# A change to a kernel

A Trainium2 kernel in raw Bass. Each change is traced through the code before it is run; then its result is given, and at the end why.

## The inputs

From the reference program:

~~~python
kernel_name = 'mk_sandwich_d1_jaxref_r4_401f01'
_drawn_inputs = setup_inputs
def setup_inputs(seed: int=0):
    np.random.seed(seed)
    _w = jnp.asarray
    def _L0_attn_setup():
        import jax, jax.numpy as jnp
        import numpy as np
        EMBED_DIM = 256
        NUM_HEADS = 16
        HEAD_DIM = EMBED_DIM // NUM_HEADS
        BATCH = 2
        SEQ = 512
        key = jax.random.key(seed)
        ks = jax.random.split(key, 9)
        f16 = jnp.float16
        def w(k):
            return (jax.random.normal(k, (EMBED_DIM, EMBED_DIM), dtype=jnp.float32) * 0.02).astype(f16)
        def b(k):
            return (jax.random.normal(k, (EMBED_DIM,), dtype=jnp.float32) * 0.02).astype(f16)
        hidden = (jax.random.normal(ks[0], (BATCH, SEQ, EMBED_DIM), dtype=jnp.float32) * 0.5).astype(f16)
        return {'hidden_states': hidden, 'wq': w(ks[1]), 'bq': b(ks[2]), 'wk': w(ks[3]), 'bk': b(ks[4]), 'wv': w(ks[5]), 'bv': b(ks[6]), 'wo': w(ks[7]), 'bo': b(ks[8])}
    _L0_attn_in = _L0_attn_setup()
    def _L0_ffn_setup():
        import jax, jax.numpy as jnp
        import numpy as np
        D, F, E, K = (256, 688, 8, 2)
        key = jax.random.key(seed)
        k0, k1, k2, k3, k4 = jax.random.split(key, 5)
        s = 0.02
        x = jax.random.normal(k0, (2, 128, D), jnp.float32)
        Ws = jax.random.normal(k1, (D, E), jnp.float32) * s
        bs = jnp.zeros((E,), jnp.float32)
        Wg = jax.random.normal(k2, (E, D, F), jnp.float32) * s
        Wu = jax.random.normal(k3, (E, D, F), jnp.float32) * s
        Wd = jax.random.normal(k4, (E, F, D), jnp.float32) * s
        return {'x': x, 'Ws': Ws, 'bs': bs, 'Wg': Wg, 'Wu': Wu, 'Wd': Wd}
    _L0_ffn_in = _L0_ffn_setup()
    _d = {'L0_attn_hidden_states': _L0_attn_in['hidden_states'], 'L0_attn_wq': _L0_attn_in['wq'], 'L0_attn_bq': _L0_attn_in['bq'], 'L0_attn_wk': _L0_attn_in['wk'], 'L0_attn_bk': _L0_attn_in['bk'], 'L0_attn_wv': _L0_attn_in['wv'], 'L0_attn_bv': _L0_attn_in['bv'], 'L0_attn_wo': _L0_attn_in['wo'], 'L0_attn_bo': _L0_attn_in['bo'], 'L0_ffn_Ws': _L0_ffn_in['Ws'], 'L0_ffn_bs': _L0_ffn_in['bs'], 'L0_ffn_Wg': _L0_ffn_in['Wg'], 'L0_ffn_Wu': _L0_ffn_in['Wu'], 'L0_ffn_Wd': _L0_ffn_in['Wd']}
    _x0 = _d['L0_attn_hidden_states']
    _d['L0_attn_hidden_states'] = jax.random.normal(jax.random.fold_in(jax.random.key(seed), 1), (8, 512, 256), dtype=_x0.dtype)
    del _x0
    return _d
def setup_inputs(seed=0):
    import zlib
    import numpy as np
    out = dict(_drawn_inputs(seed))
    spreads = {'L0_ffn_bs': (0.0, 0.1)}
    factors = {}
    for name, (base, spread) in spreads.items():
        noise = np.random.default_rng([zlib.crc32(name.encode()), seed]).standard_normal(out[name].shape)
        drawn = base * np.exp(spread * noise) if base else spread * noise
        out[name] = jnp.asarray(drawn.astype(out[name].dtype))
    for name, factor in factors.items():
        out[name] = (out[name] * factor).astype(out[name].dtype)
    return out
~~~

## The kernel

This version passes the check below. Parts that the changes do not touch are left out, as marked.

~~~python
from contextlib import ExitStack
import concourse.bass as bass
from concourse import mybir
ALU = mybir.AluOpType
ACT = mybir.ActivationFunctionType
AX = mybir.AxisListType
F32 = mybir.dt.float32
F16 = mybir.dt.float16
BF16 = mybir.dt.bfloat16
U32 = mybir.dt.uint32
P = 128
B, T, D = 8, 512, 256
H, HD = 16, 16
KD = D // P
# ... lines 15 to 17 left out
E, F = 8, 688
FC = -(-F // P)
FR = F - (FC - 1) * P
# ... lines 21 to 25 left out
def width(key_tiles):
# ... lines 27 to 31 left out
TS = 2 * P
# ... lines 33 to 38 left out
GU_UP = (FC - 1) * P
GU_LAST = 2 * GU_UP
GU = GU_LAST + P // 2 + FR
# ... lines 42 to 44 left out
WSCALE = 256.0
HSCALE = 64.0
MASK = -10000.0
INV_SCALE = float(HD) ** 0.5
def hold(eng, sem, value, spare):
    eng.wait_ge(sem, value)
    eng.sem_inc(spare, 1)
class Chain:
    def __init__(self, eng, sem, spare):
        self.eng, self.sem, self.spare, self.base, self.n = eng, sem, spare, 0, 0
    def link(self, ins):
        ins.then_inc(self.sem, 1)
        self.n += 1
        hold(self.eng, self.sem, self.base + self.n, self.spare)
    def mark(self, ins):
        ins.then_inc(self.sem, 1)
        self.n += 1
    def settle(self):
        hold(self.eng, self.sem, self.base + self.n, self.spare)
    def rebase(self, base):
        self.base, self.n = base, 0
def build(nc, x, wq, wk, wv, wo, bq, bk, bv, bo, ws, bs, wg, wu, wd, out):
# ... lines 67 to 70 left out
    with outer:
        def sb(stack, name, shape, dt):
            return stack.enter_context(nc.sbuf_tensor(name, shape, dt))
        def sem(name):
            return outer.enter_context(nc.semaphore(name))
        spare = sem("spare")
        bank = [outer.enter_context(nc.psum_tensor(f"bank{i}", [P, 512], F32)) for i in range(8)]
# ... lines 78 to 82 left out
            "rows": sb(outer, "rows", [P, QT, TOP, W // 2], F32),
            "scattered": sem("scattered"),
            "fill": sb(outer, "fill", [P, E], F32),
            "first": sb(outer, "first", [P, E], F32),
        }
        attention(nc, sb, sem, spare, bank, keep, x, wq, wk, wv, wo, bq, bk, bv, bo, ws, bs, wg, wu, wd,
                  x1_dram, xs_dram)
        experts(nc, sb, sem, spare, bank, keep, xs_dram, ys_dram)
        combine(nc, sb, sem, spare, keep, x1_dram, ys_dram, out)
# ... lines 92 to 100 left out
def attention(nc, sb, sem, spare, bank, keep, x, wq, wk, wv, wo, bq, bk, bv, bo, ws, bs, wg, wu, wd,
# ... lines 102 to 105 left out
    stack = ExitStack()
    with stack:
# ... lines 108 to 122 left out
        before = sb(stack, "before", [P, P], F16)
# ... lines 124 to 142 left out
        x1 = sb(stack, "x1", [P, QT, D], F16)
        stats = sb(stack, "stats", [P, QT, 6], F32)
        mv = sb(stack, "mv", [P, QT, 2], F16)
        veps = sb(stack, "veps", [P, QT], F16)
        std = sb(stack, "std", [P, QT], F16)
        cen = sb(stack, "cen", [P, QT, D], F16)
        rstd = sb(stack, "rstd", [P, QT], F32)
# ... lines 150 to 156 left out
        both = sb(stack, "both", [P, QT, E], F16)
# ... lines 158 to 183 left out
        var_ready = sem("var_ready")
        veps_ready = sem("veps_ready")
        std_ready = sem("std_ready")
# ... lines 187 to 244 left out
        def places(b, which, part):
            if which == 1:
                return ((keep["wd"][part][:, bass.ds(b * (FC * D), FC * D)], st_d[:, :]),)
            dst = keep["gu"][part][:, bass.ds(b * (KD * GU), KD * GU)].rearrange("p (k c) -> p k c", k=KD)
# ... lines 249 to 253 left out
        with nc.Block() as block:
            @block.sync
            def _(sp):
                def load_x(dst, b, signal):
                    sp.dma_start(dst[:, :, :], x_v[b, :, :, :]).then_inc(signal, 16)
# ... lines 259 to 261 left out
                def load_d(e):
                    sp.dma_start(st_d[:, 0:(FC - 1) * D].rearrange("p (c d) -> p c d", c=FC - 1),
                                 wd[e, 0:(FC - 1) * P, :].rearrange("(c p) d -> p c d", p=P)).then_inc(d_in, 16)
                    sp.dma_start(st_d[0:FR, (FC - 1) * D:FC * D], wd[e, (FC - 1) * P:F, :]).then_inc(d_in, 16)
                def batch(b, first, in_last, more_x):
                    hold(sp, lo_ready, 3 * b + 1, spare)
                    load_gu(wu, b, u_in)
                    if not first:
                        hold(sp, x1_ready, b, spare)
                        sp.dma_start(x1_v[b - 1, :, :, :], x1[:, :, :]).then_inc(x1_out, 16)
# ... lines 272 to 280 left out
                sp.sem_inc(x1_out, 16)
                load_x(x_sb, 0, x_in)
                for dst, src in ((wq_sb[:, :, :, :], wq), (wk_sb[:, :, :, :], wk), (wv_sb[:, :, :], wv),
# ... lines 284 to 288 left out
                    sp.dma_start(dst, src).then_inc(w_in, 16)
# ... lines 290 to 303 left out
                sp.dma_start(x1_v[B - 1, :, :, :], x1[:, :, :]).then_inc(x1_out, 16)
# ... lines 305 to 307 left out
            def _(pool):
                gp = nc.gpsimd
# ... lines 310 to 318 left out
                pool.sem_inc(ids_ready, 1)
# ... lines 320 to 343 left out
                def rsqrt(n):
                    hold(pool, var_ready, n + 1, spare)
                    gp.tensor_scalar(veps[:, :], mv[:, :, 1], LN_EPS16, None, ALU.add).then_inc(veps_ready, 1)
                    pool.wait_ge(veps_ready, n + 1)
                    gp.tensor_tensor(std[:, :], veps[:, :], power[:, 0, :], ALU.pow).then_inc(std_ready, 1)
                    pool.wait_ge(std_ready, n + 1)
                    gp.tensor_tensor(rstd[:, :], std[:, :], power[:, 1, :], ALU.pow).then_inc(rstd_ready, 1)
                def scale_stage(b, which):
                    stage, n, count = (st_gu, st_d, st_gu)[which], (KD * F, FC * D, KD * F)[which], 3 * b + which
                    pool.wait_ge(hi_ready, count + 1)
                    gp.tensor_tensor(stage[:, :], stage[:, :], wscale[:, 0:1].broadcast_to([P, n]),
                                     ALU.mult).then_inc(mul_ready, 1)
# ... lines 356 to 371 left out
                def batch(b, first, in_last, scattering):
                    for g in range(G):
                        for c in range(CUTS):
# ... lines 375 to 389 left out
                            if at == (2, 0):
                                if scattering:
                                    pool.wait_ge(keep["scattered"], 16 * TOP * QT * (b - 1))
                                    pool.sem_inc(xn2_free, 1)
# ... lines 394 to 402 left out
                pool.sem_inc(xn2_free, 1)
# ... lines 404 to 414 left out
                pool.sem_inc(xn2_free, 1)
                rsqrt(3 * B - 1)
            @block.scalar
            def _(act):
                sc = nc.scalar
                act.wait_ge(w_in, 16 * 10)
                sc.activation(bq_sb[:, :], bq16[:, :], ACT.Copy).then_inc(bias_ready, 1)
                sc.activation(bk_sb[:, :], bk16[:, :], ACT.Copy).then_inc(bias_ready, 1)
                act.wait_ge(bias_ready, 2)
                m16 = M16.rearrange("p (k t) -> p k t", k=KD)
                def take_xnT(b):
                    act.wait_ge(xnT_mm, b + 1)
                    sc.activation(xnT[:, :, :], m16, ACT.Copy).then_inc(xnT_ready, 1)
                def take_q(use, g):
                    act.wait_ge(q_mm, use + 1)
                    sc.activation(qT[:, g, :], Q_BANK[:, :], ACT.Identity, bias=bq_sb[:, g:g + 1]).then_inc(q_out, 1)
                def take_k(grp, g):
                    act.wait_ge(k_mm, grp + 1)
                    sc.activation(kT[:, g, :], K_BANK[:, :], ACT.Identity, bias=bk_sb[:, g:g + 1]).then_inc(k_out, 1)
                def take_q_max(use, g):
                    act.wait_ge(q_mm, use + 1)
                    sc.activation(qT[:, g, :], Q_BANK[:, :], ACT.Copy).then_inc(q_out, 1)
                def part(b, which):
# ... lines 438 to 442 left out
                def take_attT(b):
                    act.wait_ge(attT_mm, b + 1)
                    sc.activation(attT[:, :, :], m16, ACT.Copy).then_inc(attT_out, 1)
                def take_xn2T(b):
                    act.wait_ge(xn2T_mm, b + 1)
                    sc.activation(attT[:, :, :], m16, ACT.Copy).then_inc(xn2T_out, 1)
                def copy_rows(b):
                    act.wait_ge(xn2_ready, b + 1)
                    sc.activation(rows16[:, :, 1, 0:D], xn2, ACT.Copy).then_inc(copy_ready, 1)
                def weight(b):
                    act.wait_ge(dif_ready, b + 1)
                    sc.activation(e1[:, :], dif[:, :], ACT.Exp).then_inc(e1_ready, 1)
                def batch(b, first, in_last):
                    for g in range(G):
                        grp = G * b + g
                        for i, (j, tiles) in enumerate(FILLS):
# ... lines 459 to 461 left out
                            sc.activation(pT[:, lo:hi], ST_BANK[i % 2][:, 0:hi - lo], ACT.Exp,
                                          scale=1.0 / INV_SCALE).then_inc(p_ready, 1)
# ... lines 464 to 496 left out
            def _(dve):
# ... lines 498 to 500 left out
                v.memset(st_d[:, (FC - 1) * D:FC * D], 0.0).then_inc(zero_ready, 1)
# ... lines 502 to 511 left out
                def norm_moments(n):
# ... lines 513 to 515 left out
                    last.then_inc(var_ready, 1)
                def norm_centre(src, n):
                    dve.wait_ge(var_ready, n + 1)
# ... lines 519 to 537 left out
                def maxima(grp, g, i):
# ... lines 539 to 541 left out
                    for qt in tiles:
                        n = P * (qt + 1)
                        last = v.tensor_tensor_reduce(
                            out=unused[:, i % 2, at:at + n], in0=S_BANK[i % 2][:, at:at + n], in1=mask[:, T - n:T],
                            scale=-1.0, scalar=3.0e38, op0=ALU.add, op1=ALU.min,
# ... lines 547 to 558 left out
                def take_y(b, half):
                    dve.wait_ge(y_mm, 2 * b + half + 1)
# ... lines 561 to 568 left out
                def add_x(b):
# ... lines 570 to 572 left out
                    v.tensor_tensor(x1[:, :, :], xr_sb[:, :, :], y[:, :, :], ALU.add).then_inc(x1_ready, 1)
# ... lines 574 to 601 left out
                def route(b, at):
                    if at == 0:
                        dve.wait_ge(logit_mm, b + 1)
                        v.tensor_tensor(logit[:, :, :], LOGITS, bs_sb[:, :].unsqueeze(1).broadcast_to([P, QT, E]),
                                        ALU.add).then_inc(logit_out, 1)
# ... lines 607 to 611 left out
                    elif at == 2:
                        ch.settle()
                        v.tensor_tensor(dif[:, :], top[:, :, 1], top[:, :, 0], ALU.subtract).then_inc(dif_ready, 1)
# ... lines 615 to 630 left out
                def slots(b, at):
# ... lines 632 to 637 left out
                    elif at == 1:
                        ch.settle()
                        v.tensor_tensor(keep["fill"][:, :], keep["fill"][:, :], TOTAL, ALU.add).then_inc(rank_out, 1)
# ... lines 641 to 653 left out
                        v.tensor_copy(keep["rows"][:, :, :, :].bitcast(U32)[:, :, :, D // 2], ids[:, :, :])
                        v.tensor_copy(keep["rows"][:, :, :, D // 2 + 1], wts[:, :, :]
                                      ).then_inc(slot_ready, 1)
# ... lines 657 to 730 left out
            def _(pe):
                mm = nc.tensor.matmul
# ... lines 733 to 742 left out
                def project_k(g):
                    for k in range(KD):
                        last = mm(K_BANK[:, :], wk_sb[:, k, g, :], xnT[:, k, :], start=(k == 0), stop=(k == KD - 1))
                    last.then_inc(k_mm, 1)
                def project_v(g):
                    for t in range(QT):
                        for k in range(KD):
                            last = mm(M_BANK[:, 64 * t:64 * (t + 1)], xnT[:, k, P * t:P * (t + 1)],
                                      wv_sb[:, k, 64 * g:64 * (g + 1)], start=(k == 0), stop=(k == KD - 1))
                    last.then_inc(v_mm, 1)
                def scores_qk(g, i):
                    (j, tiles), at = S_FILLS[i], 0
                    for qt in tiles:
                        n = P * (qt + 1)
                        last = mm(S_BANK[i % 2][:, at:at + n], qT[32 * j:32 * j + 32, g, P * qt:P * (qt + 1)],
# ... lines 758 to 760 left out
                def scores_kq(g, i):
                    (j, tiles), at = FILLS[i], 0
                    for kt in tiles:
                        n = T - P * kt
                        last = mm(ST_BANK[i % 2][:, at:at + n], kT[32 * j:32 * j + 32, g, P * kt:P * (kt + 1)],
# ... lines 766 to 768 left out
                def add_maxima(g):
                    mm(Q_BANK[:, :], ident[:, :], qT[:, g, :], start=True, stop=False)
                    for t in range(QT):
                        last = mm(Q_BANK[:, P * t:P * (t + 1)], nmax[:, g % 2, t, :], ident[:, :],
                                  start=False, stop=(t == QT - 1))
                    last.then_inc(q_mm, 1)
                def values(grp, g, i):
# ... lines 776 to 778 left out
                    for kt in tiles:
                        for qt in range(kt, QT):
                            at = P_COL[kt, j] + P * (qt - kt)
                            last = mm(OUT[:, qt, j, 0:HD + 1], pT[:, at:at + P], va[:, g, kt, j, :],
                                      start=(i == 0 and qt == 0), stop=(i == NF - 1 and qt == QT - 1))
                    last.then_inc(pv_mm, 1)
                def project_out(b):
                    pe.wait_ge(attT_out, b + 1)
                    for t in range(QT):
                        for k in range(KD):
                            last = mm((Q_BANK, K_BANK)[t // 2][:, D * (t % 2):D * (t % 2 + 1)],
# ... lines 790 to 793 left out
                def logits(b):
                    pe.wait_ge(xn2T_out, b + 1)
                    for t in range(QT):
                        for s in range(3 * KD):
                            last = mm(LOGITS[:, t, :], attT[:, s // 3, P * t:P * (t + 1)], ws_part[:, s // 3, s % 3, :],
                                      start=(s == 0), stop=(s == 3 * KD - 1))
                    last.then_inc(logit_mm, 1)
                def ranks(b):
                    pe.wait_ge(both_ready, b + 1)
                    for t in range(QT):
                        for s in range(t + 1):
                            mm(RANKS[:, t, :], (before if s == t else ones)[:, :], both[:, s, :],
                               start=(s == 0), stop=(s == t))
                    for s in range(QT):
                        last = mm(TOTAL, ones[:, :], both[:, s, :], start=(s == 0), stop=(s == QT - 1))
                    last.then_inc(rank_mm, 1)
                def batch(b, first, in_last):
                    for g in range(G):
# ... lines 812 to 816 left out
                        for i in range(NF):
# ... lines 818 to 822 left out
                            if i == PV_LAG and not (first and g == 0):
# ... lines 824 to 826 left out
                            if i == 1 and g == 1 and not first:
# ... lines 828 to 831 left out
                            if i == AT_XN2_T and g == 2 and not first:
# ... lines 833 to 836 left out
                            if i == 0 and g == 3 and not first:
# ... lines 838 to 842 left out
                            if i == AT_RANKS and g == 3 and not first:
                                ranks(b - 1)
                            if i == AT_PROJECT_OUT and g == 1 and not first:
# ... lines 846 to 848 left out
                            if i == AT_MAXIMA and not (in_last and g == G - 1):
                                if g == 1 and not first:
# ... lines 851 to 858 left out
                        if not in_last:
# ... lines 860 to 864 left out
                            if g == 1 and not first:
                                pe.wait_ge(y_out, 2 * b)
                            if g == 3 and not first:
# ... lines 868 to 871 left out
                        if not in_last:
                            if g > 0:
                                pe.wait_ge(v_out, grp + 4)
                            if g == 1 and not first:
                                pe.wait_ge(attT_out, b)
                            if g == 2 and not first:
# ... lines 878 to 910 left out
                with pe.Fori(1, B - 1) as b:
                    batch(b, False, False)
                batch(B - 1, False, True)
                pe.wait_ge(att_out, G * B)
                transpose4(att, attT_mm)
                project_out(B - 1)
                pe.wait_ge(xn2_ready, B)
                transpose4(xn2, xn2T_mm)
                pe.wait_ge(y_out, 2 * B)
                logits(B - 1)
                ranks(B - 1)
# ... lines 922 to 927 stand in the diff
    M_MAX = B * T // TS
    ident, gu_part, wd_part = keep["ident"], keep["gu"], keep["wd"]
    stack = ExitStack()
    with stack:
        iota_m = sb(stack, "iota_m", [P, M_MAX], F32)
        iota_i = sb(stack, "iota_i", [P, NTILE], F32)
        one8 = sb(stack, "one8", [P, E], F32)
        pads = sb(stack, "pads", [P, E, TT, W // 2], F32)
        pad_ids = sb(stack, "pad_ids", [P, E, TT], F32)
# ... lines 937 to 941 left out
        past = sb(stack, "past", [P, NTILE, E], F32)
        pastn = sb(stack, "pastn", [P, NTILE, E], F32)
        own = sb(stack, "own", [P, NTILE], F32)
        begun = sb(stack, "begun", [P, NTILE], F32)
        rowf = sb(stack, "rowf", [P, NTILE], F32)
        ownc = sb(stack, "ownc", [P, NTILE], F32)
        table = sb(stack, "table", [P, 2, NTILE], U32)
        xin = [sb(stack, f"xin{j}", [P, TT, W // 2], F32) for j in range(2)]
        xin16 = [x[:, :, :].bitcast(F16) for x in xin]
        dest = [sb(stack, f"dest{j}", [P, TT], U32) for j in range(2)]
        share = [sb(stack, f"share{j}", [P, TT], F32) for j in range(2)]
        xT = [sb(stack, f"xT{j}", [P, KD, TS], F16) for j in range(2)]
        act_g = sb(stack, "act_g", [P, CP, 2 * TS], F32)
        hid = sb(stack, "hid", [P, CP, 2 * TS], F32)
        h1 = sb(stack, "h1", [P, CP, 2 * TS], F16)
        h2 = sb(stack, "h2", [P, CP, 2 * TS], F16)
        y_sb = [sb(stack, f"y_sb{j}", [P, TT, D], F32) for j in range(2)]
        G_BANK, U_BANK, Y_BANK = bank[0:3], bank[3:6], bank[6:8]
        XT16 = G_BANK[0][:, 0:KD * TS // 2].bitcast(F16)
# ... lines 961 to 966 left out
        xT_mm = sem("xT_mm")
        xT_ready = sem("xT_ready")
        up_mm = sem("up_mm")
        silu_ready = sem("silu_ready")
        hid_ready = sem("hid_ready")
        h1_ready = sem("h1_ready")
        h2_ready = sem("h2_ready")
        down_mm = sem("down_mm")
# ... lines 975 to 986 stand in the diff
            @block.sync
            def _(sp):
                def load(h, j):
                    row = sp.value_load(table[0:1, 0, bass.ds(2 * h + j, 1)], min_val=0, max_val=ROWS - TS)
                    sp.dma_start(xin[j][:, :, :], rows_of(xs_dram, row)).then_inc(xin_in[j], 16)
                sp.wait_ge(pad_ready, 1)
                for e in range(E):
                    row = sp.value_load(fill_u[0:1, e:e + 1], min_val=0, max_val=ROWS - TS)
                    sp.dma_start(xs_dram[bass.ds(row, TS), :].rearrange("(p t) w -> p (t w)", p=P),
# ... lines 996 to 1001 left out
                def reload(h, j):
                    hold(sp, xT_mm, 2 * h + j + 1, spare)
                    hold(sp, taken, 2 * h + j + 1, spare)
                    load(h + 1, j)
                with sp.Fori(0, (NTILE - 2) // 2) as h:
                    for j in range(2):
                        reload(h, j)
                for i in range((NTILE - 2) // 2 * 2, NTILE - 2):
                    reload(i // 2, i % 2)
            @block.gpsimd
            def _(pool):
                gp = nc.gpsimd
                any_f = dict(allow_small_or_imprecise_dtypes=True)
                gp.iota(iota_m[:, :], [[TS, M_MAX]], base=0, channel_multiplier=0, **any_f).then_inc(consts, 1)
                gp.iota(iota_i[:, :], [[1, NTILE]], base=0, channel_multiplier=0, **any_f).then_inc(consts, 1)
                gp.memset(one8[:, :], 1.0).then_inc(consts, 1)
                gp.iota(pad_ids[:, :, :], [[TS, E], [1, TT]], base=TOP * B * T, channel_multiplier=TT, **any_f
                        ).then_inc(consts, 1)
                scatter_rows(gp, keep, xs_dram, 0, 1)
                def store(h, j):
                    hold(pool, y_ready, 2 * h + j + 2, spare)
                    for t in range(TT):
                        gp.indirect_dma_start(
                            out=ys_dram[:, :], in_=y_sb[j][:, t, :], in_offset=None,
                            out_offset=bass.IndirectOffsetOnAxis(ap=dest[j][:, t:t + 1], axis=0),
                        ).then_inc(ys_out[j], 16)
                with pool.Fori(0, PAIRS) as h:
                    for j in range(2):
                        store(h, j)
                for h, j in TAIL:
                    store(h, j)
                for j in range(2):
                    pool.wait_ge(ys_out[j], 16 * TT * ((NTILE - j + 1) // 2))
            @block.scalar
            def _(act):
                sc = nc.scalar
                def take_xT(i, j):
                    act.wait_ge(xT_mm, i + 1)
# ... lines 1040 to 1056 stand in the diff
                with act.Fori(0, PAIRS) as h:
                    for j in range(2):
                        tile(2 * h + j, j, False)
                for h, j in TAIL:
                    tile(2 * h + j, j, 2 * h + j == NTILE - 1)
            @block.vector
            def _(dve):
                v = nc.vector
                dve.sem_inc(y_ready, 1)
                ch = Chain(dve, plan, spare)
                v.tensor_copy(fill_u[:, :], keep["fill"][:, :])
                ch.link(v.memset(pads[:, :, :, :], 0.0))
                dve.wait_ge(consts, 4)
                v.tensor_copy(pads[:, :, :, :].bitcast(U32)[:, :, :, D // 2], pad_ids[:, :, :]).then_inc(pad_ready, 1)
                ch.link(v.tensor_tensor(count[:, :], keep["fill"][:, :], keep["first"][:, :], ALU.subtract))
                ch.link(v.tensor_tensor(over[:, :, :], count[:, :].unsqueeze(2).broadcast_to([P, E, M_MAX]),
                                        iota_m[:, :].unsqueeze(1).broadcast_to([P, E, M_MAX]), ALU.is_gt))
                ch.link(v.reduce_sum(tiles[:, :], over[:, :, :], AX.X))
                ch.link(v.tensor_tensor_scan(cum[:, :], one8[:, :], tiles[:, :], 0.0, ALU.mult, ALU.add))
                ch.link(v.tensor_tensor(past[:, :, :], iota_i[:, :].unsqueeze(2).broadcast_to([P, NTILE, E]),
                                        cum[:, :].unsqueeze(1).broadcast_to([P, NTILE, E]), ALU.is_ge))
                v.tensor_tensor(pastn[:, :, :], past[:, :, :], tiles[:, :].unsqueeze(1).broadcast_to([P, NTILE, E]),
                                ALU.mult)
                ch.link(v.reduce_sum(own[:, :], past[:, :, :], AX.X))
                ch.link(v.reduce_sum(begun[:, :], pastn[:, :, :], AX.X))
                ch.link(v.tensor_tensor(rowf[:, :], iota_i[:, :], begun[:, :], ALU.subtract))
                ch.link(v.tensor_scalar(rowf[:, :], rowf[:, :], float(TS), None, ALU.mult))
                ch.link(v.scalar_tensor_tensor(rowf[:, :], own[:, :], float(REGION), rowf[:, :], ALU.mult, ALU.add))
                ch.link(v.tensor_scalar(ownc[:, :], own[:, :], float(E - 1), None, ALU.min))
                v.tensor_copy(table[:, 0, :], rowf[:, :])
                v.tensor_copy(table[:, 1, :], ownc[:, :]).then_inc(table_ready, 1)
                def tile(h, j, first):
                    i = 2 * h + j
                    dve.wait_ge(xin_in[j], 16 * h + 16)
                    if not first:
# ... lines 1092 to 1108 stand in the diff
                        last = v.tensor_scalar(y_sb[j][:, t, :], Y_BANK[t][:, 0:D], share[j][:, t:t + 1],
                                               1.0 / (WSCALE * HSCALE), ALU.mult, ALU.mult)
                    last.then_inc(y_ready, 1)
                for j in range(2):
                    tile(0, j, True)
                with dve.Fori(1, PAIRS) as h:
                    for j in range(2):
                        tile(h, j, False)
                for h, j in TAIL:
                    tile(h, j, False)
            @block.tensor
            def _(pe):
                mm = nc.tensor.matmul
                def transpose_rows(h, j):
                    pe.wait_ge(xin_in[j], 16 * h + 16)
                    for k in range(KD):
                        for t in range(TT):
                            last = nc.tensor.transpose(XT16[:, TS * k + P * t:TS * k + P * (t + 1)],
# ... lines 1127 to 1178 stand in the diff
    x1_v = x1_dram.rearrange("(i t p) d -> i p t d", t=TT, p=P)
    ys_v = ys_dram[0:TOP * B * T, :].rearrange("(i t p r) d -> i p t (r d)", t=TT, p=P, r=TOP)
    out_v = out.rearrange("b (h t p) d -> (b h) p t d", t=TT, p=P)
    stack = ExitStack()
# ... lines 1183 to 1195 stand in the diff
        sum_ready = sem("sum_ready")
        eps_ready = sem("eps_ready")
# ... lines 1198 to 1203 stand in the diff
            @block.sync
            def _(sp):
                def load(h, j):
                    sp.dma_start(ys[j][:, :, :], ys_v[2 * h + j, :, :, :]).then_inc(ys_in[j], 16)
# ... lines 1208 to 1214 stand in the diff
                for j in range(2):
                    load(0, j)
                    load_x1(0, j)
                with sp.Fori(0, N // 2 - 1) as h:
                    for j in range(2):
                        hold(sp, sum_ready, 2 * h + j + 1, spare)
                        load(h + 1, j)
                        store(h, j)
                        load_x1(h + 1, j)
                for j in range(2):
                    store(N // 2 - 1, j)
                for j in range(2):
                    sp.wait_ge(stored[j], 8 * N + 16)
            @block.gpsimd
# ... lines 1229 to 1269 stand in the diff
    import concourse.bacc as bacc
    from concourse.bass_utils import run_bass_kernel_spmd
    a = {k: np.ascontiguousarray(v) for k, v in inputs.items()}
    def by_head(w):
        w = w.T.reshape(KD, P, G, J, HD)
        r = np.zeros((KD, P, G, J, 32), w.dtype)
        r[..., :HD] = w
        return np.ascontiguousarray(r.reshape(KD, P, G, P).transpose(1, 0, 2, 3))
# ... lines 1278 to 1300 left out
~~~

## The check

Each version is built for the chip and then run in the instruction-level simulator with its race detector on. The run must end, and the outputs must be finite and agree with the reference within bounds. A version can fail by a data race, a semaphore race, a deadlock, NaN or inf, wrong values, a read of memory that it has not written, or a refusal by the build. The simulator fills memory that was never written with NaN and refuses most reads of bytes that still belong to an earlier tile.

## Change 1, to the kernel above

~~~diff
--- before.py
+++ after.py
@@ -922,6 +922,7 @@
 def experts(nc, sb, sem, spare, bank, keep, xs_dram, ys_dram):
     NTILE = TILES
     PAIRS = (NTILE - 1) // 2
+    UNROLL = 4
     TAIL = [(i // 2, i % 2) for i in range(2 * PAIRS, NTILE)]
     TT = TS // P
     CP = FC // 2
@@ -975,12 +976,15 @@
         y_ready = sem("y_ready")
         taken = sem("taken")
         ys_out = [sem(f"ys_out{j}") for j in range(2)]
-        def blocks(c):
-            if 2 * (c + 1) * P <= F:
-                return ((slice(0, P), slice(0, 2 * TS), G_BANK[c][:, :], U_BANK[c][:, :]),)
-            g_last = G_BANK[c][:, TS:2 * TS]
-            return ((slice(0, P), slice(0, TS), G_BANK[c][:, 0:TS], U_BANK[c][:, 0:TS]),
-                    (slice(0, FR), slice(TS, 2 * TS), g_last[0:FR, :], g_last[P // 2:P // 2 + FR, :]))
+        def block_of(n):
+            if n < CP - 1:
+                return slice(0, P), n, slice(0, 2 * TS), G_BANK[n][:, :], U_BANK[n][:, :]
+            c = CP - 1
+            if n == c:
+                return slice(0, P), c, slice(0, TS), G_BANK[c][:, 0:TS], G_BANK[c][:, TS:2 * TS]
+            both = U_BANK[c][:, 0:TS]
+            return slice(0, FR), c, slice(TS, 2 * TS), both[0:FR, :], both[P // 2:P // 2 + FR, :]
+        NB = CP + 1
         def rows_of(dram, row):
             return dram[bass.ds(row, TS), :].rearrange("(t p) d -> p t d", p=P)
         with nc.Block() as block:
@@ -1040,17 +1044,23 @@
                     sc.activation(xT[j][:, :, :], XT16.rearrange("p (k t) -> p k t", k=KD), ACT.Copy
                                   ).then_inc(xT_ready, 1)
                 def tile(i, j, is_last):
-                    for c in range(CP):
-                        act.wait_ge(up_mm, CP * i + c + 1)
-                        for rows, cols, gate, _ in blocks(c):
-                            last = sc.activation(act_g[rows, c, cols], gate, ACT.Silu,
-                                                 scale=1.0 / WSCALE)
-                        last.then_inc(silu_ready, 1)
-                        act.wait_ge(hid_ready, CP * i + c + 1)
+                    def silu(n):
+                        rows, c, cols, gate, _ = block_of(n)
+                        act.wait_ge(up_mm, NB * i + n + 1)
+                        sc.activation(act_g[rows, c, cols], gate, ACT.Silu, scale=1.0 / WSCALE
+                                      ).then_inc(silu_ready, 1)
+                    def high(n):
+                        rows, c, cols, _, _ = block_of(n)
+                        act.wait_ge(hid_ready, NB * i + n + 1)
                         act.wait_ge(down_mm, i + 1)
-                        for rows, cols, _, _ in blocks(c):
-                            last = sc.activation(h1[rows, c, cols], hid[rows, c, cols], ACT.Copy)
-                        last.then_inc(h1_ready, 1)
+                        sc.activation(h1[rows, c, cols], hid[rows, c, cols], ACT.Copy).then_inc(h1_ready, 1)
+                    for n in range(NB - 2):
+                        silu(n)
+                        high(n)
+                    silu(NB - 2)
+                    silu(NB - 1)
+                    high(NB - 2)
+                    high(NB - 1)
                     if not is_last:
                         take_xT(i + 1, 1 - j)
                 take_xT(0, 0)
@@ -1092,17 +1102,23 @@
                         dve.wait_ge(ys_out[j], 16 * TT * h)
                     v.tensor_copy(dest[j][:, :], xin[j][:, :, :].bitcast(U32)[:, :, D // 2])
                     v.tensor_copy(share[j][:, :], xin[j][:, :, D // 2 + 1]).then_inc(taken, 1)
-                    for c in range(CP):
-                        dve.wait_ge(silu_ready, CP * i + c + 1)
-                        for rows, cols, _, other in blocks(c):
-                            last = v.scalar_tensor_tensor(hid[rows, c, cols], other, HSCALE / WSCALE,
-                                                          act_g[rows, c, cols], ALU.mult, ALU.mult)
-                        last.then_inc(hid_ready, 1)
-                        dve.wait_ge(h1_ready, CP * i + c + 1)
-                        for rows, cols, _, _ in blocks(c):
-                            last = v.tensor_tensor(h2[rows, c, cols], hid[rows, c, cols], h1[rows, c, cols],
-                                                   ALU.subtract)
-                        last.then_inc(h2_ready, 1)
+                    def hidden(n):
+                        rows, c, cols, _, other = block_of(n)
+                        dve.wait_ge(silu_ready, NB * i + n + 1)
+                        v.scalar_tensor_tensor(hid[rows, c, cols], other, HSCALE / WSCALE, act_g[rows, c, cols],
+                                               ALU.mult, ALU.mult).then_inc(hid_ready, 1)
+                    def low(n):
+                        rows, c, cols, _, _ = block_of(n)
+                        dve.wait_ge(h1_ready, NB * i + n + 1)
+                        v.tensor_tensor(h2[rows, c, cols], hid[rows, c, cols], h1[rows, c, cols], ALU.subtract
+                                        ).then_inc(h2_ready, 1)
+                    for n in range(NB - 2):
+                        hidden(n)
+                        low(n)
+                    hidden(NB - 2)
+                    hidden(NB - 1)
+                    low(NB - 2)
+                    low(NB - 1)
                     dve.wait_ge(down_mm, i + 2)
                     dve.wait_ge(taken, i + 1)
                     for t in range(TT):
@@ -1127,52 +1143,65 @@
                                                        xin16[j][:, t, P * k:P * (k + 1)], ident[:, :])
                     last.then_inc(xT_mm, 1)
                 def up(i, j, c, col):
+                    last = None
                     for half in range(2):
                         n, cols = 2 * c + half, slice(TS * half, TS * (half + 1))
-                        if n < FC - 1:
-                            sources = ((G_BANK[c], n * P, P), (U_BANK[c], GU_UP + n * P, P))
+                        if half and c == CP - 1:
+                            last.then_inc(up_mm, 1)
+                        if n < FC - 2:
+                            sources = ((G_BANK[c][:, cols], n * P, P), (U_BANK[c][:, cols], GU_UP + n * P, P))
+                        elif n == FC - 2:
+                            sources = ((G_BANK[c][:, 0:TS], n * P, P), (G_BANK[c][:, TS:2 * TS], GU_UP + n * P, P))
                         else:
-                            sources = ((G_BANK[c], GU_LAST, GU - GU_LAST),)
+                            sources = ((U_BANK[c][:, 0:TS], GU_LAST, GU - GU_LAST),)
                         for dst, at, width in sources:
                             for s in range(2 * KD):
                                 k, part = s // 2, s % 2
-                                last = mm(dst[0:width, cols], gu_part[part][:, bass.ds(col + (k * GU + at), width)],
+                                last = mm(dst[0:width, :], gu_part[part][:, bass.ds(col + (k * GU + at), width)],
                                           xT[j][:, k, :], start=(s == 0), stop=(s == 2 * KD - 1))
                     last.then_inc(up_mm, 1)
                 def down(i, col):
                     for c in range(FC):
                         rows = P if c < FC - 1 else FR
                         if c % 2 == 0:
-                            pe.wait_ge(h1_ready, CP * i + c // 2 + 1)
+                            pe.wait_ge(h1_ready, NB * i + c // 2 + 1)
                         for s, (h, w) in enumerate(((h1, 0), (h1, 1), (h2, 0))):
-                            if c % 2 == 0 and s == 2:
-                                pe.wait_ge(h2_ready, CP * i + c // 2 + 1)
                             for t in range(TT):
+                                if c % 2 == 0 and s == 2 and t == 0:
+                                    pe.wait_ge(h2_ready, NB * i + c // 2 + 1)
+                                if c == FC - 2 and s == 2 and t == TT - 1:
+                                    pe.wait_ge(h2_ready, NB * i + NB)
                                 at = (c % 2) * TS + t * P
                                 last = mm(Y_BANK[t][:, 0:D], h[0:rows, c // 2, at:at + P],
                                           wd_part[w][0:rows, bass.ds(col + c * D, D)],
                                           start=(c == 0 and s == 0), stop=(c == FC - 1 and s == 2))
                     last.then_inc(down_mm, 1)
-                def tile(h, j, is_last):
+                def expert_of(i):
+                    return pe.value_load(table[0:1, 1, bass.ds(i, 1)], min_val=0, max_val=E - 1)
+                def tile(h, j, is_last, expert):
                     i = 2 * h + j
-                    expert = pe.value_load(table[0:1, 1, bass.ds(i, 1)], min_val=0, max_val=E - 1)
                     col_gu, col_d = expert * (KD * GU), expert * (FC * D)
                     pe.wait_ge(xT_ready, i + 1)
                     for c in range(CP):
                         up(i, j, c, col_gu)
                     if not is_last:
-                        pe.wait_ge(silu_ready, CP * i + 1)
+                        pe.wait_ge(silu_ready, NB * i + 1)
                         transpose_rows(h + j, 1 - j)
                     pe.wait_ge(y_ready, i + 1)
+                    following = None if is_last else expert_of(i + 1)
                     down(i, col_d)
+                    return following
                 pe.sem_inc(down_mm, 1)
                 pe.wait_ge(table_ready, 1)
                 transpose_rows(0, 0)
-                with pe.Fori(0, PAIRS) as h:
-                    for j in range(2):
-                        tile(h, j, False)
-                for h, j in TAIL:
-                    tile(h, j, 2 * h + j == NTILE - 1)
+                LOOPS = (NTILE - 1) // UNROLL
+                with pe.Fori(0, LOOPS) as h:
+                    expert = expert_of(UNROLL * h)
+                    for n in range(UNROLL):
+                        expert = tile(UNROLL // 2 * h + n // 2, n % 2, False, expert)
+                expert = expert_of(UNROLL * LOOPS)
+                for i in range(UNROLL * LOOPS, NTILE):
+                    expert = tile(i // 2, i % 2, i == NTILE - 1, expert)
 def combine(nc, sb, sem, spare, keep, x1_dram, ys_dram, out):
     TT = 2
     N = NT // TT
@@ -1183,13 +1212,13 @@
     with stack:
         ys = [sb(stack, f"ys{j}", [P, TT, TOP * D], F32) for j in range(2)]
         x1 = [sb(stack, f"x1c{j}", [P, TT, D], F16) for j in range(2)]
-        total = sb(stack, "total", [P, TT, D], F32)
+        total = [sb(stack, f"total{j}", [P, TT, D], F32) for j in range(2)]
         res = [sb(stack, f"res{j}", [P, TT, D], F32) for j in range(2)]
-        nrm = sb(stack, "nrm", [P, TT, D], F32)
-        stats = sb(stack, "stats3", [P, TT, 6], F32)
-        mv = sb(stack, "mv3", [P, TT, 2], F32)
-        std = sb(stack, "std3", [P, TT], F32)
-        rstd = sb(stack, "rstd3", [P, TT], F32)
+        nrm = [sb(stack, f"nrm{j}", [P, TT, D], F32) for j in range(2)]
+        stats = [sb(stack, f"stats3_{j}", [P, TT, 6], F32) for j in range(2)]
+        mv = [sb(stack, f"mv3_{j}", [P, TT, 2], F32) for j in range(2)]
+        std = [sb(stack, f"std3_{j}", [P, TT], F32) for j in range(2)]
+        rstd = [sb(stack, f"rstd3_{j}", [P, TT], F32) for j in range(2)]
         eps = sb(stack, "eps", [P, 1], F32)
         ys_in = [sem(f"ys_in{j}") for j in range(2)]
         x1_in = [sem(f"x1_in{j}") for j in range(2)]
@@ -1198,6 +1227,7 @@
         cchain = sem("cchain")
         var_ready = sem("var_ready3")
         std_ready = sem("std_ready3")
+        nrm_ready = sem("nrm_ready")
         fin = sem("fin")
         stored = [sem(f"stored{j}") for j in range(2)]
         with nc.Block() as block:
@@ -1208,7 +1238,7 @@
                 def load_x1(h, j):
                     sp.dma_start(x1[j][:, :, :], x1_v[2 * h + j, :, :, :]).then_inc(x1_in[j], 16)
                 def store(h, j):
-                    hold(sp, fin, 2 * h + j + 1, spare)
+                    hold(sp, fin, 2 * h + j + 3, spare)
                     sp.dma_start(out_v[2 * h + j, :, :, :], res[j][:, :, :]).then_inc(stored[j], 16)
                 for j in range(2):
                     sp.sem_inc(stored[j], 16)
@@ -1229,41 +1259,63 @@
             def _(pool):
                 gp = nc.gpsimd
                 gp.memset(eps[:, :], LN_EPS).then_inc(eps_ready, 1)
+                pool.sem_inc(fin, 2)
+                with pool.Fori(0, N // 2) as h:
+                    for j in range(2):
+                        n = 2 * h + j
+                        pool.wait_ge(x1_in[j], 16 * h + 16)
+                        pool.wait_ge(stored[j], 16 * h + 16)
+                        pool.wait_ge(nrm_ready, n + 1)
+                        gp.tensor_tensor(res[j][:, :, :], nrm[j][:, :, :], x1[j][:, :, :], ALU.add).then_inc(fin, 1)
             @block.scalar
             def _(act):
                 act.wait_ge(eps_ready, 1)
-                with act.Fori(0, N) as i:
-                    act.wait_ge(var_ready, i + 1)
-                    nc.scalar.activation(std[:, :], mv[:, :, 1], ACT.Sqrt, bias=eps[:, 0:1]).then_inc(std_ready, 1)
+                with act.Fori(0, N // 2) as h:
+                    for j in range(2):
+                        act.wait_ge(var_ready, 2 * h + j + 1)
+                        nc.scalar.activation(std[j][:, :], mv[j][:, :, 1], ACT.Sqrt, bias=eps[:, 0:1]
+                                             ).then_inc(std_ready, 1)
             @block.vector
             def _(dve):
                 v = nc.vector
                 ch = Chain(dve, cchain, spare)
-                with dve.Fori(0, N // 2) as h:
-                    for j in range(2):
-                        n = 2 * h + j
-                        ch.rebase(4 * n)
-                        dve.wait_ge(ys_in[j], 16 * (h + 1))
-                        v.tensor_tensor(total[:, :, :], ys[j][:, :, 0:D], ys[j][:, :, D:2 * D], ALU.add
+                def step(h, j, first=False, second=False, last=False):
+                    n = 2 * h + j
+                    ch.rebase(2 * n)
+                    if first:
+                        ch.n = 1
+                    if not (first or second):
+                        dve.wait_ge(nrm_ready, n - 1)
+                    if not last:
+                        dve.wait_ge(ys_in[j], 16 * h + 16)
+                        v.tensor_tensor(total[j][:, :, :], ys[j][:, :, 0:D], ys[j][:, :, D:2 * D], ALU.add
                                         ).then_inc(sum_ready, 1)
+                    if not first:
+                        dve.wait_ge(std_ready, n)
+                        ch.mark(v.reciprocal(rstd[1 - j][:, :], std[1 - j][:, :]))
+                    if not last:
                         dve.wait_ge(sum_ready, n + 1)
                         for t in range(TT):
-                            last = v.bn_stats(stats[:, t, :], total[:, t, :])
-                        ch.link(last)
+                            done = v.bn_stats(stats[j][:, t, :], total[j][:, t, :])
+                        ch.mark(done)
+                    ch.settle()
+                    if not last:
                         for t in range(TT):
-                            last = v.bn_aggr(mv[:, t, :], stats[:, t, :])
-                        last.then_inc(var_ready, 1)
-                        dve.wait_ge(var_ready, n + 1)
-                        dve.wait_ge(std_ready, n + 1)
-                        ch.link(v.reciprocal(rstd[:, :], std[:, :]))
+                            done = v.bn_aggr(mv[j][:, t, :], stats[j][:, t, :])
+                        done.then_inc(var_ready, 1)
+                    if not first:
+                        dve.wait_ge(fin, n)
                         for t in range(TT):
-                            last = v.tensor_scalar(nrm[:, t, :], total[:, t, :], mv[:, t, 0:1], rstd[:, t:t + 1],
-                                                   ALU.subtract, ALU.mult)
-                        ch.link(last)
-                        dve.wait_ge(x1_in[j], 16 * h + 16)
-                        dve.wait_ge(stored[j], 16 * h + 16)
-                        ch.link(v.tensor_tensor(res[j][:, :, :], nrm[:, :, :], x1[j][:, :, :], ALU.add))
-                        dve.sem_inc(fin, 1)
+                            done = v.tensor_scalar(nrm[1 - j][:, t, :], total[1 - j][:, t, :], mv[1 - j][:, t, 0:1],
+                                                   rstd[1 - j][:, t:t + 1], ALU.subtract, ALU.mult)
+                        done.then_inc(nrm_ready, 1)
+                dve.sem_inc(cchain, 1)
+                step(0, 0, first=True)
+                step(0, 1, second=True)
+                with dve.Fori(1, N // 2) as h:
+                    for j in range(2):
+                        step(h, j)
+                step(N // 2, 0, last=True)
 _OUT = ("out_0", (B, T, D), "float32")
 def kernel(**inputs):
     import numpy as np
~~~

### Trace

1. Hunks in order.
- `UNROLL = 4`.
- `blocks` becomes `block_of(n)`, `NB = CP + 1`; the last chunk pair splits into two blocks in `G_BANK[2]` and `U_BANK[2]`.
- ACT `tile`: `silu`/`high` per block; `up_mm`, `silu_ready`, `hid_ready`, `h1_ready` count NB per tile.
- DVE `tile`: `hidden`/`low` likewise, with `h2_ready`.
- PE `up`, `down`, `tile`: new PSUM places, moved waits, `expert_of` prefetch, loop by four.
- `combine`: `total`, `nrm`, `stats`, `mv`, `std`, `rstd` doubled; `nrm_ready`; store waits `fin` +3; the residual add moves to Pool; ACT and DVE pipelined.

2. Constants: F=688, FC=6, FR=48, CP=3, NB=4, TS=256, TT=2, GU-GU_LAST=112. Blocks 0, 1: `G_BANK[n]`, `U_BANK[n]`. Block 2: gate `G_BANK[2][:,0:256]`, up `G_BANK[2][:,256:512]`. Block 3: `U_BANK[2][0:48,0:256]` and `[64:112,0:256]`. In `up`, n=4 writes both halves of `G_BANK[2]`; n=5 writes `U_BANK[2][0:112,0:256]`. These match. The second `start` in `G_BANK[2]` comes after the first group has ended, and the Trainium skill, PSUM page, says it clears bits and leaves data, so the gate values survive. `up_mm` rises after c=0, c=1, n=4 and n=5: four per tile, as `NB*i+n+1` expects.

3. Bank collisions? `silu(2)` and `hidden(2)` read `G_BANK[2]` while PE writes n=5 into `U_BANK[2]`: different banks. `silu(3)` reads `U_BANK[2]` while `hidden(2)` reads `G_BANK[2]`. `hidden(n)` waits `silu_ready NB*i+n+1`, which orders the two readers of a shared bank. The XT16 transpose into `G_BANK[0]` waits `silu_ready NB*i+1`; DVE reads only `U_BANK[0]` for block 0. The split keeps each pair apart.

4. Does `up` of tile i+1 overwrite banks still read? `down(i)` at c=4, s=2, t=1 waits `h2_ready NB*i+4`, raised by `low(3)`, which waited `h1_ready` 4i+4 from `high(3)`, which waited `hid_ready` 4i+4, the fourth in-order DVE completion. All reads of tile i from `G_BANK` and `U_BANK` by `silu` and `hidden` are therefore done. `xT_ready i+2` covers the XT16 read before `up` rewrites `G_BANK[0]`.

5. `down` reads. c=0: h1≥4i+1, h2≥4i+1. c=2: 4i+2. c=4 reads `h[0:128,2,0:256]`, block 2: h1≥4i+3, h2≥4i+3 at t=0. c=5 reads `h1[0:48,2,256:512]`, block 3, with no `h1_ready 4i+4` wait. Is it ordered? The `h2_ready NB*i+NB` wait precedes every c=5 matmul in PE order and implies `high(3)` completed, through `low(3)`'s wait on `h1_ready`. That wait closes it.

6. Rewrites of `act_g`, `hid`, `h1`, `h2` in tile i+1: `silu` waits `up_mm`, raised by matmuls behind the h2 wait of step 4. `hidden` follows through `silu_ready`. `high` waits `down_mm i+2` (preset 1, so `down(i)` is complete), and `low` follows `high`. Order for deadlock: silu0, hidden0, high0, low0, and so on to silu2, silu3, hidden2, hidden3, high2, high3, low2, low3; each wait is met by an earlier item. `take_xT(i+1)` needs the transpose, issued before `down(i)`.

7. PE loop. `tile(2h+n//2, n%2)` gives i=4h+n. `LOOPS=(NTILE-1)//4` keeps 4·LOOPS ≤ NTILE-1, so the prefetch i+1 stays in the table and the last tile lies in the tail. `transpose_rows(h+j,1-j)` yields tile i+1. `table` is read after `table_ready`. The value of TILES is left out. Five `value_load`s per loop body raise register use; on the register budget the Trainium skill does not say.

8. `combine` chain, `cchain` preset 1. step 0: base 0, n=1, bn_stats mark gives 2, settle 2. step 1: base 2, reciprocal 3, bn_stats 4, settle 4. step n ends at 2n+2. Last step, n=N: reciprocal gives 2N+1, settle 2N+1. Each settle asks for the full count so far.

9. DVE reads in step n. bn_stats waits `sum_ready n+1`; bn_aggr and the `rstd` read follow the settle. `tensor_scalar` reads `mv[1-j]`, written in step n-1: `std_ready n` comes from ACT, which waited `var_ready n`. `total[1-j]` was covered by `sum_ready n` in step n-1. The last step has j=0, so it normalises tile N-1 in buffer 1, as needed for even N.

10. DVE rewrites in step n. `total[j]` was read by the `tensor_scalar` of step n-1 for tile n-2, whose increment is the (n-1)th of `nrm_ready`; `wait_ge(nrm_ready, n-1)` covers it. `mv[j]`: the same wait covers the DVE reader, and ACT's sqrt of tile n-2 is covered by `std_ready n`. `rstd[1-j]` was read in step n-2, `nrm_ready n-2`, implied; at n=1 there is no earlier reader. `stats[j]` was read by bn_aggr of tile n-2, covered through `var_ready` and `std_ready`.

11. ACT rewrites `std[j]` for tile n after `var_ready n+1`. The reciprocal of tile n-2 ran in step n-1 and was settled there, before bn_aggr of step n. No gap.

12. `nrm` against Pool. `fin` is 2 at first and m+3 after Pool tile m. Step n writes `nrm` for tile n-1, last read by Pool tile n-3, whose completion gives `fin` = n. `wait_ge(fin, n)` is exact for n≥3. For n=1 the wait is 1 while the first update jumps 0→2 in one `sem_inc`; one increment alone meets it. Could this be flagged as a semaphore race? The printed code waits `bias_ready` and similar at exact values only, and on waits for a skipped value the Trainium skill does not say. The wait is met by the same increment on every schedule and guards no data, since `nrm[0]` is first written there.

13. Pool and SP. Pool tile n waits `x1_in[j] 16h+16`, `stored[j] 16h+16` (preset 16, so store h-1 has landed) and `nrm_ready n+1`. All operands are SBUF, legal for Pool; `x1` is F16 beside F32, a mix also in `rsqrt` (F16 `std`, F32 `rstd`). SP `store` holds `fin n+3`, then `load_x1(h+1,j)` overwrites `x1[j]` after Pool's read. Is a `stored[j]` wait ambiguous? Store h follows `fin` from Pool tile (h,j), which follows that wait; `x1_in` likewise.

14. Deadlock? SP for tile n: `sum_ready n+1`, load tile n+2, hold `fin n+3`. Pool tile n needs DVE step n+1, which needs `ys` of tile n+1, loaded in SP's turn n-1, and `fin n+1` from Pool tile n-2. For n=0, step 1 uses the prologue load. For the last tile, step N needs only `std_ready N` and `fin N`. The final `stored[j]` count is unchanged at 8N+16.

15. Weighing. SBUF growth is about 4 KiB in a small scope. No certain fault was found. Possible ones, in order: register use in the PE loop at build, then the `fin` wait at 1. The riskiest new access is the c=5 read of `h1` block 3, closed by `pe.wait_ge(h2_ready, NB * i + NB)`. The version is expected to pass.

Verdict before the run: it passes the check (chance of passing: 70 in 100).

### Result

The version passed the check.

## Why change 1 passed

A near version failed with a data race:

~~~text
RaceCondition: Single-core race (core 0)
WRITE(total0) without proper synchronization with prior op READ(total0) which is DVE instruction #2507, but this WRITE is only synchronized with DVE instructions through #2504.
Prior Instruction I-7972 : DVE TensorScalarPtr wait:S[fin]>=1 out=[dt.float32@nrm0_set:[[512, 128], [1, 256]]] in=[dt.float32@total0_set:[[512, 128], [1, 256]], dt.float32@mv3_0_set:[[4, 128], [1, 1]], dt.float32@rstd3_set:[[2, 128], [1, 1]]] op0=AluOpType.subtract reverse0=False op1=AluOpType.mult reverse1=False apply_transpose=False is_tensor_scalar_addr=False is_scalar_tensor_tensor=False is_tensor_tensor_scan=False negate_second_output=False 
[cut]
~~~

From that version to this one:

~~~diff
--- before.py
+++ after.py
@@ -1219,5 +1219,5 @@
         mv = [sb(stack, f"mv3_{j}", [P, TT, 2], F32) for j in range(2)]
         std = [sb(stack, f"std3_{j}", [P, TT], F32) for j in range(2)]
-        rstd = sb(stack, "rstd3", [P, TT], F32)
+        rstd = [sb(stack, f"rstd3_{j}", [P, TT], F32) for j in range(2)]
         eps = sb(stack, "eps", [P, 1], F32)
         ys_in = [sem(f"ys_in{j}") for j in range(2)]
@@ -1280,9 +1280,11 @@
                 v = nc.vector
                 ch = Chain(dve, cchain, spare)
-                def step(h, j, first=False, last=False):
+                def step(h, j, first=False, second=False, last=False):
                     n = 2 * h + j
                     ch.rebase(2 * n)
                     if first:
                         ch.n = 1
+                    if not (first or second):
+                        dve.wait_ge(nrm_ready, n - 1)
                     if not last:
                         dve.wait_ge(ys_in[j], 16 * h + 16)
@@ -1291,5 +1293,5 @@
                     if not first:
                         dve.wait_ge(std_ready, n)
-                        ch.mark(v.reciprocal(rstd[:, :], std[1 - j][:, :]))
+                        ch.mark(v.reciprocal(rstd[1 - j][:, :], std[1 - j][:, :]))
                     if not last:
                         dve.wait_ge(sum_ready, n + 1)
@@ -1306,9 +1308,9 @@
                         for t in range(TT):
                             done = v.tensor_scalar(nrm[1 - j][:, t, :], total[1 - j][:, t, :], mv[1 - j][:, t, 0:1],
-                                                   rstd[:, t:t + 1], ALU.subtract, ALU.mult)
+                                                   rstd[1 - j][:, t:t + 1], ALU.subtract, ALU.mult)
                         done.then_inc(nrm_ready, 1)
                 dve.sem_inc(cchain, 1)
                 step(0, 0, first=True)
-                step(0, 1)
+                step(0, 1, second=True)
                 with dve.Fori(1, N // 2) as h:
                     for j in range(2):
~~~

The weakest place was the rewrite of `total[j]` in the pipelined `combine`. In `step` n the Vector engine writes `total[j]` with the new sum, while the `tensor_scalar` at the end of step n-1 read that same buffer as `total[1 - j]` for tile n-2. The old loop closed this with `ch.link(last)` after the `tensor_scalar`; the change replaces it with `done.then_inc(nrm_ready, 1)`, after the step's only `ch.settle()`.

The line that holds it is `dve.wait_ge(nrm_ready, n - 1)`. Step 1 raises `nrm_ready` to 1 and step 2 waits for 1; steps 0 and 1 skip the wait through `first` and `second`, having no earlier reader.

The near version lacked that wait. It also had a single `rstd`, a difference that does not touch `total0`. Its message names the reader I-7972, a `TensorScalarPtr` with `wait:S[fin]>=1` that reads `total0` and writes `nrm0`: step 1. The write is cut from the message; the sum is the only printed writer of `total[0]`, and the next one stands in step 2. It was synchronized only through #2504, likely step 1's settled `bn_stats`, while the read is #2507.

The rule comes from the message, for these two Vector instructions: the write after the read on the same engine needs a wait or an explicit drain; program order does not count. The Trainium skill, "VectorE: DVE Perf Modes", measures only the read-after-write case as unsafe, so harm on a chip from the missing wait is not run.

The trace in hindsight. One clause is false: step 14 says step N needs only `std_ready N` and `fin N`, but step N also waits `nrm_ready` at N-1 and settles `cchain`. Both are raised by the Vector engine's own earlier instructions, so the conclusion of no deadlock stands. Step 10 decided it: it paired the write of `total[j]` with the read in step n-1 and counted `wait_ge(nrm_ready, n-1)` correctly. Step 15 named the c=5 read of `h1` as the riskiest access; the near version's failure points to `total[j]` instead. The pass settles two doubts for the check: the build accepts five `value_load`s per loop body (step 7), and the wait for `fin` at 1 is not flagged (step 12). Step 9 rested on an even N whose `NT` is left out, and step 13 closed the F16 and F32 mix on Pool by likeness to `rsqrt`.

To carry over. When a loop on one engine is software-pipelined and a blocking link after an instruction becomes an increment meant for another engine, find the next write on the same engine to each buffer that instruction reads, and check that a wait that covers its completion, directly or through another engine, or an explicit drain stands before that write.
